# # Shortened start-up of the adaLN kernel: earlier `ones` and `ct` signals, the first modulation-weight load in two pieces, fewer warm-up matmuls, block 1's first statistics pass split around the first sigmoid of block 0

A Trainium2 kernel in raw Bass, reviewed for correctness before it was run.

## The reference

~~~python
import numpy as np
import jax
import jax.numpy as jnp
def _softmax(x, axis=-1):
    return jax.nn.softmax(x, axis=axis)
def _gelu(x):
    return jax.nn.gelu(x, approximate=True)
def _silu(x):
    return jax.nn.silu(x)
def _sigmoid(x):
    return jax.nn.sigmoid(x)
def _layernorm(x, axis=-1, eps=1e-05):
    m = jnp.mean(x, axis=axis, keepdims=True)
    v = jnp.var(x, axis=axis, keepdims=True)
    return (x - m) / jnp.sqrt(v + eps)
def _scatter_add(tgt, idx, src, axis=0):
    return tgt.at[idx].add(src)
def _segment_sum(src, seg, n):
    return jax.ops.segment_sum(src, seg, n)
kernel_name = 'mk_adaln_d1_jaxref_r2_8eb56f'
def setup_inputs(seed: int=0):
    np.random.seed(seed)
    _w = jnp.asarray
    def _L0_attn_setup():
        import jax, jax.numpy as jnp
        import numpy as np
        DIM = 512
        EPS = 1e-12
        def _rmsnorm(x, gamma):
            norm = jnp.sqrt(jnp.sum(x * x, axis=-1, keepdims=True))
            scale = jnp.asarray(np.sqrt(x.shape[-1]), x.dtype)
            return x / jnp.maximum(norm, EPS) * scale * gamma
        key = jax.random.key(seed)
        k1, k2, k3 = jax.random.split(key, 3)
        b, n, d = (2, 2048, DIM)
        x = jax.random.normal(k1, (b, n, d), dtype=jnp.float32)
        w_qkva = jax.random.normal(k2, (3 * d, d), dtype=jnp.float32) * (1.0 / np.sqrt(d))
        gamma = jnp.ones((d,), dtype=jnp.float32)
        return {'x': x, 'gamma': gamma, 'w_qkva': w_qkva}
    _L0_attn_in = _L0_attn_setup()
    def _L0_ffn_setup():
        import jax, jax.numpy as jnp
        import numpy as np
        K = 2
        CAP_FACTOR = 1.25
        key = jax.random.key(seed)
        ks = jax.random.split(key, 6)
        B, T, C, H, E = (8, 1024, 512, 2048, 8)
        return {'x': jax.random.normal(ks[0], (B, T, C), dtype=jnp.float32), 'Wr': jax.random.normal(ks[1], (C, E), dtype=jnp.float32) * 0.02, 'W1': jax.random.normal(ks[2], (E, C, H), dtype=jnp.float32) * 0.02, 'b1': jax.random.normal(ks[3], (E, H), dtype=jnp.float32) * 0.02, 'W2': jax.random.normal(ks[4], (E, H, C), dtype=jnp.float32) * 0.02, 'b2': jax.random.normal(ks[5], (E, C), dtype=jnp.float32) * 0.02}
    _L0_ffn_in = _L0_ffn_setup()
    _L0_c = _w((lambda *s: np.random.randn(*s).astype(np.float32) * 0.05)(4, 512))
    _L0_wmod = _w((lambda *s: np.random.randn(*s).astype(np.float32) * 0.05)(512, 6 * 512) * 512 ** (-0.5))
    _d = {'L0_attn_x': _L0_attn_in['x'], 'L0_attn_gamma': _L0_attn_in['gamma'], 'L0_attn_w_qkva': _L0_attn_in['w_qkva'], 'L0_ffn_Wr': _L0_ffn_in['Wr'], 'L0_ffn_W1': _L0_ffn_in['W1'], 'L0_ffn_b1': _L0_ffn_in['b1'], 'L0_ffn_W2': _L0_ffn_in['W2'], 'L0_ffn_b2': _L0_ffn_in['b2'], 'L0_c': _L0_c, 'L0_wmod': _L0_wmod}
    _x0 = _d['L0_attn_x']
    _d['L0_attn_x'] = jax.random.normal(jax.random.fold_in(jax.random.key(seed), 1), (4, 2048, 512), dtype=_x0.dtype)
    del _x0
    return _d
def reference(L0_attn_x, L0_attn_gamma, L0_attn_w_qkva, L0_ffn_Wr, L0_ffn_W1, L0_ffn_b1, L0_ffn_W2, L0_ffn_b2, L0_c, L0_wmod):
    def _L0_attn_ref(x, gamma, w_qkva):
        import jax, jax.numpy as jnp
        import numpy as np
        DIM = 512
        EPS = 1e-12
        def _rmsnorm(x, gamma):
            norm = jnp.sqrt(jnp.sum(x * x, axis=-1, keepdims=True))
            scale = jnp.asarray(np.sqrt(x.shape[-1]), x.dtype)
            return x / jnp.maximum(norm, EPS) * scale * gamma
        d = x.shape[-1]
        xn = _rmsnorm(x, gamma)
        qkva = jnp.einsum('bnd,ed->bne', xn, w_qkva)
        q, kv, a = (qkva[..., :d], qkva[..., d:2 * d], qkva[..., 2 * d:])
        a = jax.nn.sigmoid(a)
        def binary_operator(e_i, e_j):
            a_i, kv_i = e_i
            a_j, kv_j = e_j
            return (a_j * a_i, a_j * kv_i + kv_j)
        _, kv_scan = jax.lax.associative_scan(binary_operator, (a, kv), axis=1)
        return q * kv_scan
    def _L0_ffn_ref(x, Wr, W1, b1, W2, b2):
        import jax, jax.numpy as jnp
        import numpy as np
        K = 2
        CAP_FACTOR = 1.25
        B, T, C = x.shape
        E = Wr.shape[1]
        capacity = int(T / E * CAP_FACTOR)
        probs = jax.nn.softmax(x @ Wr, axis=-1)
        topk_probs, topk_experts = jax.lax.top_k(probs, K)
        S = T * K
        e_flat = topk_experts.reshape(B, S)
        p_flat = topk_probs.reshape(B, S)
        x_rep = jnp.repeat(x, K, axis=1)
        onehot = jax.nn.one_hot(e_flat, E, dtype=jnp.int32)
        pos_all = jnp.cumsum(onehot, axis=1) - onehot
        pos = jnp.take_along_axis(pos_all, e_flat[..., None], axis=-1)[..., 0]
        keep = pos < capacity
        pos_c = jnp.minimum(pos, capacity - 1)
        b_idx = jnp.broadcast_to(jnp.arange(B)[:, None], (B, S))
        buf = jnp.zeros((E, B, capacity, C), dtype=x.dtype)
        buf = buf.at[e_flat, b_idx, pos_c].add(x_rep * keep[..., None].astype(x.dtype))
        h = jax.nn.relu(jnp.einsum('ebnc,ech->ebnh', buf, W1) + b1[:, None, None, :])
        y = jnp.einsum('ebnh,ehc->ebnc', h, W2) + b2[:, None, None, :]
        y_tok = y[e_flat, b_idx, pos_c]
        y_tok = y_tok * keep[..., None].astype(x.dtype) * p_flat[..., None]
        out = y_tok.reshape(B, T, K, C).sum(axis=2)
        return out
    x = L0_attn_x
    mod = (_silu(L0_c) @ L0_wmod).reshape(L0_c.shape[0], 6, 1, -1)
    sa, ca, ga, sb, cb, gb = (mod[:, 0], mod[:, 1], mod[:, 2], mod[:, 3], mod[:, 4], mod[:, 5])
    ga = (2 * (ga >= 0) - 1) * jnp.maximum(jnp.abs(ga), 0.25)
    gb = (2 * (gb >= 0) - 1) * jnp.maximum(jnp.abs(gb), 0.25)
    h = _layernorm(x, axis=-1) * (1 + ca) + sa
    x = x + ga * _L0_attn_ref(h, L0_attn_gamma, L0_attn_w_qkva)
    h = _layernorm(x, axis=-1) * (1 + cb) + sb
    x = x + gb * _L0_ffn_ref(h, L0_ffn_Wr, L0_ffn_W1, L0_ffn_b1, L0_ffn_W2, L0_ffn_b2)
    return x
_drawn_inputs = setup_inputs
def setup_inputs(seed=0):
    import zlib
    import numpy as np
    out = dict(_drawn_inputs(seed))
    spreads = {'L0_attn_gamma': (1.0, 0.2)}
    factors = {'L0_ffn_Wr': 4.154,
     'L0_ffn_W1': 4.39,
     'L0_ffn_b1': 8.0,
     'L0_ffn_W2': 3.63,
     'L0_ffn_b2': 26.619}
    for name, (base, spread) in spreads.items():
        noise = np.random.default_rng([zlib.crc32(name.encode()), seed]).standard_normal(out[name].shape)
        drawn = base * np.exp(spread * noise) if base else spread * noise
        out[name] = jnp.asarray(drawn.astype(out[name].dtype))
    for name, factor in factors.items():
        out[name] = (out[name] * factor).astype(out[name].dtype)
    return out
~~~

## The kernel before

This version passed the check below.

Parts that the change does not touch are left out, as marked.

~~~python
from contextlib import ExitStack
import concourse.bass as bass
from concourse import mybir
ALU = mybir.AluOpType
ACT = mybir.ActivationFunctionType
AX = mybir.AxisListType.X
F32 = mybir.dt.float32
F16 = mybir.dt.float16
I32 = mybir.dt.int32
ABSMAX = bass.bass_isa.ReduceOp.absmax
P = 128
B, T, D = 4, 2048, 512
TOKENS = B * T
KC = D // P
E = 8
H = 2048
HC = H // P
CAP = int(T / E * 1.25)
SLOTS = B * CAP
NSLOTS = E * SLOTS
BLK = 512
TB = BLK // P
NB = TOKENS // BLK
BPB = T // BLK
UNIT = 2 * CAP
UT = UNIT // P
ROW = 2 * D + 8
META = D
KEXP = 4
HID_SHIFT = 2.0 ** -9
B1_SHIFT = 2.0 ** -18
TINY = 2.0 ** -100
FAR = 1.0e6
MODW = 6 * D + 8
NCH = 14
NRT = 28
XSCALE = 16.0
BIG = 1.0e30
MOD_LINKS = 14
MOD_BANK = {0: 6, 1: 5, 2: 2, 3: 3, 4: 4, 5: 1}
ROW_DONE = {1: 1, 0: 2, 2: 3, 3: 4, 4: 5, 5: 6}
WQ_LINKS = 12
WLINKS = 20
W2_MAX = (14, 16, 18, 20)
W2_SCALE = 21
W2_HI = (24, 26, 28, 30)
W2_LO = (25, 27, 29, 31)
NP = HC // 2
PERIOD = 7
SLOT_P1, SLOT_P2, SLOT_P6, SLOT_P5, SLOT_P7, SLOT_P4, SLOT_P3 = 0, 3, 4, 6, 8, 12, 16
SLOT_R0, SLOT_R1, SLOT_H11, SLOT_R2, SLOT_H22, SLOT_Q21, SLOT_H21, SLOT_H12 = 1, 5, 5, 9, 11, 13, 14, 18
SLOT_C11, SLOT_L11, SLOT_C22, SLOT_L22, SLOT_L21, SLOT_C12, SLOT_L12 = 4, 6, 10, 12, 15, 17, 20
NSLOT = PERIOD * (NP - 1) + SLOT_L12 + 1
NLINK = 12
WARM = 48
PLAIN = 2
W2_NEXT = 6
EXPONENT = 0x7F800000
def build_program(nc, x, gamma, wq, wr, w1, b1, w2, b2, ct, wmod, out):
    xf = x.rearrange("b t d -> (b t) d")
    rows = nc.dram_tensor("slot_rows", [NSLOTS, ROW // 2], I32, kind="Internal").ap()
    mod_rows = nc.dram_tensor("mod_rows", [B, MODW], F32, kind="Internal").ap()
    with ExitStack() as ctx:
        def sb(name, shape, dt):
            return ctx.enter_context(nc.sbuf_tensor(name, shape, dt))
        def sem(name):
            return ctx.enter_context(nc.semaphore(name))
        def sems(name, n):
            return [sem(f"{name}{i}") for i in range(n)]
        reg_a = sb("reg_a", [P, 2 * KC * H], F16)
        reg_b = sb("reg_b", [P, 2 * HC * D], F16)
        reg_c = sb("reg_c", [P, 2 * HC * UNIT], F16)
        reg_d = sb("reg_d", [P, 4 * 2048], F32)
        reg_e = sb("reg_e", [P, 15392], F32)
        w1s = [reg_a[:, (1 - s) * KC * H:(2 - s) * KC * H].rearrange("p (c h) -> p c h", c=KC) for s in range(2)]
        w2s = reg_b[:, :].rearrange("p (s c d) -> p s c d", s=2, c=HC)
        hid = reg_c[:, :].rearrange("p (s c n) -> p s c n", s=2, c=HC)
        stage = reg_d[:, :].rearrange("p (q n) -> p q n", q=4)
        xbuf = reg_b[:, :].bitcast(F32).rearrange("p (s t d) -> p s t d", s=4, t=TB)
        wqs = reg_c[:, 0:8 * 3 * D].rearrange("p (s c e) -> p s c e", s=2, c=KC)
# ... lines 81 to 141 left out
        upper = sb("upper", [P, P], F16)
        ones = sb("ones", [P, P], F16)
        junk = sb("junk", [P, 3, BLK], mybir.dt.bfloat16)
        cts = sb("cts", [P, KC, B], F32)
        csig = sb("csig", [P, KC, B], F32)
        silc = sb("silc", [P, KC, B], F32)
# ... lines 148 to 204 left out
        sli = sb("sli", [P, 2, 2, TB], I32)
        idi = sb("idi", [P, TB], I32)
        idf = sb("idf", [P, TB], F32)
        ecur = sb("ecur", [P, 1], F32)
        meta = sb("meta", [P, 2, UT, 3], F32)
        midx = sb("midx", [P, 2, UT], I32)
        gt = sb("gt", [P, 3, UT], F32)
        b1r = sb("b1r", [P, HC], F32)
        b1s = sb("b1s", [P, B, HC], F32)
        wmx = sb("wmx", [P, 8], F32)
        wm = sb("wm", [P, 2, 11], F32)
        wmg = sb("wmg", [P, 2], F32)
        wex = sb("wex", [P, 2], F32)
        wsc = sb("wsc", [P, 2], F32)
        wis = sb("wis", [P, 2], F32)
        bank = [ctx.enter_context(nc.psum_tensor(f"bank{i}", [P, 512], F32)) for i in range(8)]
        bank_a, bank_kv, bank_q, bank_t, bank_r = bank[0], bank[1:3], bank[3:5], bank[5:7], bank[7]
        def turn_bank(n, t):
            return (bank[5], bank[6], bank[4], bank[7])[t] if n == NB - 1 else bank_t[t % 2]
        bank_h, bank_y = bank[0:4], [bank[4], bank[7]]
        bank_u, bank_p2, bank_v = bank[0:3], bank[6], [bank[3], bank[5]]
        s_const = sem("s_const")
        s_zrow = sem("s_zrow")
        s_cd = sem("s_cd")
        s_small = sem("s_small")
        s_wmod = sems("s_wmod", 6)
        s_wqraw = sems("s_wqraw", KC)
        s_wmax = sem("s_wmax")
        s_mod0 = sem("s_mod0")
        s_mrow1 = sem("s_mrow1")
        s_spread = sem("s_spread")
        s_pm = sem("s_pm")
        s_warm = sem("s_warm")
        s_pmt = sem("s_pmt")
        s_modc2 = sem("s_modc2")
        s_csig = sem("s_csig")
        s_silc = sem("s_silc")
        s_modmm = sem("s_modmm")
        s_dch = sem("s_dch")
        s_modw = sem("s_modw")
        s_max0 = sem("s_max0")
        s_maxt = sem("s_maxt")
        s_modc = sem("s_modc")
        s_wch0 = sem("s_wch0")
        s_gat = sem("s_gat")
        s_shb = sem("s_shb")
        s_wqhi = sem("s_wqhi")
        s_wqlo = sem("s_wqlo")
        s_init = sem("s_init")
        s_x = sems("s_xin", 4)
        s_ma = sem("s_ma")
# ... lines 256 to 363 left out
        def rt_at(q, j):
            return (BPB * NRT + 1) * q + NRT * j + NRT + 1
        def tok(ap, n):
            return ap[bass.ds(n * BLK, BLK), :].rearrange("(t p) d -> p t d", p=P)
        def fill_max(e, which):
            return 8 * (e - 1) + 2 * which
        def fill_w1(e):
            return 8 * (e - 1) + 4
        def fill_w2(e):
            return 8 * (e - 1) + 6
        def pairs_to(v):
            return NP * (v - PLAIN)
        rows16 = rows.bitcast(F16)
        def slot_cols(v):
            return rows16[bass.ds(v * UNIT, UNIT), 0:2 * D]
        def slot_meta(v):
            return rows[bass.ds(v * UNIT, UNIT), META:META + 4].rearrange("(t p) n -> p t n", p=P)
        @block.sync
        def _(sp):
            def load_x(q, j):
                sp.dma_start(xbuf[:, j, :, :], tok(xf, 4 * q + j)).then_inc(s_x[j], 16)
            def load_mod(q, k, s):
                src = mod_rows[bass.ds(q, 1), k * D:(k + 2) * D].to_broadcast([P, 2 * D])
                dst = mods[:, (0 if k == 0 else 2):(2 if k == 0 else 4), :].rearrange("p m d -> p (m d)")
                sp.dma_start(dst, src).then_inc(s, 16)
            sp.dma_start(cts[:, :, :], ct).then_inc(s_small, 16)
            sp.dma_start(gam[:, :], gamma).then_inc(s_small, 16)
            sp.dma_start(wrr[:, :, :], wr).then_inc(s_small, 16)
            wm = wmod.rearrange("(c p) n -> p c n", p=P)
            def load_wmod(m):
                dst = (stage[:, m, :] if m < 4 else wmod_hi[:, m - 4, :]).rearrange("p (c n) -> p c n", c=KC)
                sp.dma_start(dst, wm[:, :, m * D:(m + 1) * D]).then_inc(s_wmod[m], 16)
            def load_wq(c):
                sp.dma_start(wq_raw[:, c, :], wq[c * P:(c + 1) * P, :]).then_inc(s_wqraw[c], 16)
            load_wmod(1)
            load_x(0, 0)
            load_wmod(0)
            load_wq(0)
            load_wq(1)
            load_wmod(2)
            load_wq(2)
            load_wmod(3)
            load_wq(3)
            load_wmod(4)
            load_wmod(5)
            def fill(e, b):
                s0 = e * SLOTS + b * CAP
                z0 = b % 2 * (P // 2)
                half, whole = (s0, s0 + P // 2) if z0 else (s0 + 2 * P, s0)
                sp.dma_start(rows[whole:whole + 2 * P, :].rearrange("(t p) n -> p t n", p=P),
                             zrow[:, :].unsqueeze(1).to_broadcast([P, 2, ROW // 2])).then_inc(s_init, 16)
                sp.dma_start(rows[half:half + P // 2, :], zrow[z0:z0 + P // 2, :]).then_inc(s_init, 16)
            def turn_x(q, j):
                n = 4 * q + j
                wait_alone(sp, s_qkv, 12 * (n - 1))
                for t in range(TB):
                    wait_alone(sp, s_xlo, TB * n + t + 1)
                    sp.dma_start_transpose(xns[:, j % 2, :, :, t * P:(t + 1) * P].rearrange("p s c n -> p (s c) n"),
                                           xrow[:, t, :]).then_inc(s_xn, 16)
            def turn_h(q, j):
# ... lines 424 to 428 left out
            def step(q, j, i):
# ... lines 430 to 461 left out
                if i == 0:
                    for c in range(4):
                        sp.dma_start(stage[:, c, :], w1[0, c * P:(c + 1) * P, :]).then_inc(s_stg[c], 16)
                    sp.dma_start(b1r[:, :], b1[0, :, :]).then_inc(s_b1, 16)
                if has(i, -1):
# ... lines 467 to 480 left out
            def load_w2(e):
                for c in range(4):
                    wait(sp, s_wlo, 8 * e + c + 1)
                    sp.dma_start(stage[:, c, :].rearrange("p (c d) -> p c d", c=4),
                                 w2[e, c * 4 * P:(c + 1) * 4 * P, :]
                                 .rearrange("(c p) d -> p c d", p=P)).then_inc(s_stg[c], 16)
# ... lines 487 to 502 left out
            def bring_w2(e, n, f):
                for q in range(4):
                    c0 = 8 * f + 2 * q
                    bring(n + f, q, w2[e, c0 * P:(c0 + 2) * P, :].rearrange("(c p) d -> p c d", p=P))
            def next_unit(v):
                if v == PLAIN:
# ... lines 509 to 562 left out
        def _(pool):
# ... lines 564 to 615 left out
            def all_max(e, which):
# ... lines 617 to 619 left out
                else:
                    wait_alone(pool, s_nch, NLINK * (e - 1) + (8 if which else 3))
                    src = wm[:, which, 9:10]
                g.partition_all_reduce(wmg[:, which:which + 1], src, P, ABSMAX).then_inc(s_wall, 1)
            rstd1(0)
# ... lines 625 to 636 left out
            rstd2(NB - 1)
            g.partition_all_reduce(pmy[:, 1:2], pmy[:, 0:1], P, ABSMAX).then_inc(s_warm, 1)
            scatter(NB - 2)
            all_max(0, 1)
            scatter(NB - 1)
            for k in range(4):
                pool.wait_ge(s_out[k], 16 * BPB)
            for e in range(E):
                for u in range(2):
                    if e + 1 < E and u == 1:
                        all_max(e + 1, 1)
                    for t in range(UT):
                        if e + 1 < E and u == 0 and t == (2 if e else 3):
                            all_max(e + 1, 0)
                        i = UT * u + t
                        wait_alone(pool, s_yo, 2 * UT * e + i + 1)
                        g.indirect_dma_start(
                            out=out, out_offset=bass.IndirectOffsetOnAxis(ap=midx[:, u, t:t + 1], axis=0),
                            in_=yo[:, i % 2, :], in_offset=None, compute_op=ALU.add).then_inc(s_add[i % 2], 16)
                        wait(pool, s_add[i % 2], 16 * (UT * e + i // 2 + 1))
                        pool.sem_inc(s_added, 1)
        @block.scalar
        def _(act):
            a = nc.scalar
            act.sem_inc(s_hhi, 4)
            act.wait_ge(s_small, 48)
            a.activation(csig[:, :, :], cts[:, :, :], ACT.Sigmoid).then_inc(s_csig, 1)
            def stats1(q, j):
                n = 4 * q + j
                wait(act, s_x[j], 16 * (q + 1))
                for t in range(TB):
                    if t < 2:
                        wait(act, s_var1, TB * (n - 1) + t + 3)
                    else:
                        wait(act, s_sum1, TB * n + t - 1)
                    a.activation(junka[:, t % 2, :], xbuf[:, j, t, :], ACT.Copy,
                                 accum_out=sum1[:, t:t + 1]).then_inc(s_sum1, 1)
                wait(act, s_sum1, TB * n + TB)
                wait(act, s_a1, TB * n)
                a.activation(nm1[:, 0, :], sum1[:, :], ACT.Copy, scale=-1.0 / D).then_inc(s_nm1, 1)
                a.activation(nm1[:, 1, :], sum1[:, :], ACT.Copy, scale=-(float(D) ** -1.5)).then_inc(s_nm1, 1)
                wait(act, s_nm1, 2 * n + 2)
                wait(act, s_r1, n)
                for t in range(TB):
                    if t >= 2:
                        wait(act, s_var1, TB * n + t - 1)
                    a.activation(junka[:, t % 2, :], xbuf[:, j, t, :], ACT.Square, bias=nm1[:, 1, t:t + 1],
                                 scale=float(D) ** -0.5, accum_out=vs1[:, t:t + 1]).then_inc(s_var1, 1)
            def square(n):
                wait(act, s_rn, n)
                for t in range(TB):
                    wait(act, s_h1, TB * n + t + 1)
                    wait(act, s_sq, TB * n + t - 1)
                    dst = junka[:, 2, :] if t % 2 == 0 else junk[:, 0, :]
                    a.activation(dst, h1[:, t, :], ACT.Square, scale=float(D) ** -0.5 / XSCALE,
                                 accum_out=ss1[:, t:t + 1]).then_inc(s_sq, 1)
            def hi1(n):
                wait(act, s_xn, 16 * TB * n)
                wait(act, s_rn, n + 1)
                for t in range(TB):
                    a.activation(xrow[:, t, 0:D], h1[:, t, :], ACT.Copy, scale=rn1[:, t:t + 1]).then_inc(s_xhi, 1)
            def mean2(q, j):
                n = 4 * q + j
                wait(act, s_x2, TB * n + TB)
                wait(act, s_a2, TB * n)
                a.activation(nm2[:, 0, :], sum2[:, :], ACT.Copy, scale=-1.0 / D).then_inc(s_nm2, 1)
                a.activation(nm2[:, 1, :], sum2[:, :], ACT.Copy, scale=-(float(D) ** -1.5)).then_inc(s_nm2, 1)
# ... lines 704 to 721 left out
                    wait(act, s_ht, 16 * TB * (n - 1))
                for t in range(t0, t1):
                    wait(act, s_h2, TB * n + t + 1)
                    a.activation(row[:, n % 2, t, 0:D], h2[:, t, :], ACT.Copy).then_inc(s_rhi, 1)
            def sent(n):
                wait(act, s_send[n % 2], 2 * TB * 16 * (n // 2 + 1))
            stats1(0, 0)
            def mod_copy(m):
                act.wait_ge(s_modmm, ROW_DONE[m])
                if m == 5:
                    act.wait_ge(s_modc, 1)
                a.activation(modr[0:B, m * D:(m + 1) * D], bank[MOD_BANK[m]][0:B, :], ACT.Copy,
                             bias=1.0 if m == 4 else 0.0).then_inc(s_modc2, 1)
            mod_copy(0)
            act.wait_ge(s_spread, 2)
            a.activation(mods[:, 0, :], bank[0][:, :], ACT.Copy).then_inc(s_mod0, 1)
            square(0)
            hi1(0)
            act.wait_ge(s_wch0, WQ_LINKS - 4)
            for c in range(KC):
                act.wait_ge(s_wqraw[c], 16)
            for c in range(KC):
                a.activation(wqs[:, 0, c, :], wq_raw[:, c, :], ACT.Copy, scale=gsc[:, c:c + 1]).then_inc(s_wqhi, 1)
            for m in range(2, 6):
                mod_copy(m)
            stats1(0, 1)
            act.wait_ge(s_wch0, WQ_LINKS)
            def sigmoid(n, c):
                wait(act, s_qkv, 12 * n + 3 * c + 1)
                wait(act, s_scn, KC * n + c - 1)
                if n == NB - 1 and c == 0:
                    act.wait_ge(s_out[1], 16 * BPB)
                    act.wait_ge(s_a2, TB * (NB - 2))
                a.activation(sig_of(n)[:, c % 2, :], bank_a[:, :], ACT.Sigmoid, scale=iq[:, 0:1]).then_inc(s_sig, 1)
            def step(q, j, i):
                n = 4 * q + j
                if has(i, 0):
                    sigmoid(n, 0)
                if has(i, 1):
                    square(n + 1)
                if has(i, -1):
                    pq, pj = rel(q, j, -1)
                    mean2(pq, pj)
                if i == 0:
                    sigmoid(n, 1)
                if has(i, 1):
                    hi1(n + 1)
                if has(i, 0) and i > 0:
                    sigmoid(n, 1)
                if has(i, -2):
                    exps(n - 2)
                if has(i, -1):
                    var2(n - 1, 0, TB)
                if has(i, 0):
                    sigmoid(n, 2)
                    sigmoid(n, 3)
                if has(i, -1):
                    row_hi(n - 1, 0, TB)
                if has(i, 2):
                    stats1(*rel(q, j, 2))
                if 6 <= i <= 8:
                    w_hi_quarter(0, 0, i - 6)
                if i == 14:
                    w_hi_quarter(0, 0, 3)
            def w_hi_quarter(e, which, c):
# ... lines 787 to 790 left out
                else:
# ... lines 792 to 794 left out
                    d = w2s[:, 0, 4 * c:4 * c + 4, :].rearrange("p c d -> p (c d)")
                a.activation(d, stage[:, c, :], ACT.Copy, scale=wsc[:, which:which + 1]).then_inc(s_whi, 1)
            def w_hi(e, which):
                for c in range(4):
# ... lines 799 to 865 left out
            def w2_hi(e, k):
# ... lines 867 to 869 left out
                wait(act, s_mm2, 2 * UT * e + 1)
                c0 = 8 * f + 2 * q
                a.activation(w2s[:, 0, c0:c0 + 2, :], stage_q[:, q, :, :], ACT.Copy,
                             scale=wsc[:, 1:2]).then_inc(s_chi, 1)
            def w_cast(w, q, f, s):
# ... lines 875 to 899 left out
                        wait(act, s_tlo, v - PLAIN + 1)
                        for t in range(NSLOT):
                            for p in range(NP):
                                pair_step(v, p, t - PERIOD * p)
                            if u == 0 and t % PERIOD == 3 and t // PERIOD < 8:
                                w2_hi(e, t // PERIOD)
                    if u == 1 and e + 1 < E:
                        blocks_hi(e + 1, 0)
                        sums_hi(e + 1, 0)
                    if PLAIN <= v + 1 < 2 * E:
                        x_hi(v + 1)
                    if u == 1 and e + 1 < E:
                        blocks_hi(e + 1, 1)
                        sums_hi(e + 1, 1)
        @block.vector
        def _(dve):
            v_ = nc.vector
            links = [0]
            def link(ins):
                links[0] += 1
                ins.then_inc(s_dch, 1)
                dve.wait_ge(s_dch, links[0])
            dve.sem_inc(s_rt, NRT + 1)
            dve.sem_inc(s_hlo, 4)
            dve.sem_inc(s_yd, 2)
            for e in range(E):
                v_.memset(rev[:, :, e:e + 1], float(E - e)).then_inc(s_cd, 1)
                v_.memset(lim[:, e:e + 1], float(e * SLOTS + CAP)).then_inc(s_cd, 1)
                v_.memset(cm[:, e:e + 1], e * SLOTS / P).then_inc(s_cd, 1)
                v_.memset(cb[:, e:e + 1], e * SLOTS / P).then_inc(s_cd, 1)
            dve.wait_ge(s_csig, 1)
            dve.wait_ge(s_small, 48)
            v_.tensor_tensor(silc[:, :, :], csig[:, :, :], cts[:, :, :], ALU.mult).then_inc(s_silc, 1)
            v_.memset(ecur[:, :], 0.0).then_inc(s_cd, 1)
            v_.memset(ones32[:, :], 1.0).then_inc(s_cd, 1)
            v_.memset(ones[:, :], 1.0).then_inc(s_cd, 1)
            v_.memset(modr[0:B, 6 * D:MODW], 0.0).then_inc(s_cd, 1)
            dve.wait_ge(s_const, 3)
            v_.tensor_copy(idf[:, :], idi[:, :]).then_inc(s_cd, 1)
            def apply1(q, j, part):
                n = 4 * q + j
                if part == 0:
                    wait(dve, s_nm1, 2 * n + 1)
                    wait(dve, s_xlo, TB * n)
                    if j == 0:
                        wait(dve, s_ma, 16 * q)
                    for t in range(TB):
                        v_.scalar_tensor_tensor(h1[:, t, :], xbuf[:, j, t, :], nm1[:, 0, t:t + 1], mods[:, 1, :],
                                                ALU.add, ALU.mult).then_inc(s_a1, 1)
                else:
                    wait(dve, s_r1, n + 1)
                    if n == 0:
                        dve.wait_ge(s_mod0, 1)
                    for t in range(TB):
                        wait(dve, s_a1, TB * n + t + 1)
                        v_.scalar_tensor_tensor(h1[:, t, :], h1[:, t, :], rs1[:, t:t + 1], mods[:, 0, :],
                                                ALU.mult, ALU.add).then_inc(s_h1, 1)
            def lo1(n, t0=0, t1=TB):
                for t in range(t0, t1):
                    wait(dve, s_xhi, TB * n + t + 1)
                    v_.scalar_tensor_tensor(xrow[:, t, D:2 * D], h1[:, t, :], rn1[:, t:t + 1], xrow[:, t, 0:D],
# ... lines 961 to 965 left out
                    wait(dve, s_rlo, TB * n)
                    if j == 0:
                        wait(dve, s_mb, 16 * (q + 1))
                    for t in range(TB):
                        v_.scalar_tensor_tensor(h2[:, t, :], xbuf[:, j, t, :], nm2[:, 0, t:t + 1], mods[:, 3, :],
                                                ALU.add, ALU.mult).then_inc(s_a2, 1)
                else:
                    wait(dve, s_r2, n + 1)
                    for t in range(TB):
                        wait(dve, s_a2, TB * n + t + 1)
                        v_.scalar_tensor_tensor(h2[:, t, :], h2[:, t, :], rs2[:, t:t + 1], mods[:, 2, :],
                                                ALU.mult, ALU.add).then_inc(s_h2, 1)
            def add_y(n, j, t):
                wait(dve, s_t2, TB * n + t + 1)
                wait(dve, s_nm2, 2 * n)
                v_.scalar_tensor_tensor(xbuf[:, j, t, :], turn_bank(n, t)[:, :], 1.0, xbuf[:, j, t, :],
                                        ALU.mult, ALU.add, accum_out=sum2[:, t:t + 1]).then_inc(s_x2, 1)
            def pow2(lk, mx, ex, s_out, i_out):
                lk(v_.tensor_scalar(mx, mx, TINY, None, ALU.max))
                lk(v_.tensor_scalar(ex.bitcast(I32), mx.bitcast(I32), EXPONENT, None, ALU.bitwise_and))
                lk(v_.tensor_scalar(s_out.bitcast(I32), ex.bitcast(I32), -1.0, float((254 + KEXP) << 23),
                                    ALU.mult, ALU.add))
                lk(v_.tensor_scalar(i_out.bitcast(I32), ex.bitcast(I32), float(-(KEXP << 23)), None, ALU.add))
            dve.wait_ge(s_const, 5)
            v_.tensor_copy(zrow[:, :].bitcast(F32)[:, META + 3:META + 4], zid[:, :]).then_inc(s_zrow, 1)
            dve.wait_ge(s_small, 48)
            v_.tensor_reduce(mx0[:, 1:2], wrr[:, :, :].rearrange("p c e -> p (c e)"), AX, ALU.max,
                             apply_absolute_value=True).then_inc(s_max0, 1)
            v_.tensor_reduce(mx0[:, 2:3], gam[:, :], AX, ALU.max, apply_absolute_value=True).then_inc(s_max0, 1)
            def gate(m):
                gsrc = modr[0:B, m * D:(m + 1) * D]
                link(v_.tensor_scalar(modt[0:B, 0:D], gsrc, 0.0, 2.0, ALU.is_ge, ALU.mult))
                link(v_.scalar_tensor_tensor(modt[0:B, D:2 * D], gsrc, -1.0, gsrc, ALU.mult, ALU.max))
                link(v_.tensor_scalar(modt[0:B, D:2 * D], modt[0:B, D:2 * D], 0.25, None, ALU.max))
                link(v_.scalar_tensor_tensor(gsrc, modt[0:B, 0:D], -1.0, modt[0:B, D:2 * D], ALU.add, ALU.mult))
            wlinks = [0]
            def wlink(ins):
                wlinks[0] += 1
                ins.then_inc(s_wch0, 1)
                dve.wait_ge(s_wch0, wlinks[0])
            dve.wait_ge(s_modmm, ROW_DONE[1])
            v_.tensor_scalar(modr[0:B, D:2 * D], bank[MOD_BANK[1]][0:B, :], 1.0, None, ALU.add).then_inc(s_mrow1, 1)
            dve.wait_ge(s_spread, 1)
            v_.tensor_copy(mods[:, 1, :], bank[1][:, :]).then_inc(s_modc, 1)
            dve.wait_ge(s_modc, 1)
            apply1(0, 0, 0)
            def wq_max(c):
                dve.wait_ge(s_wqraw[c], 16)
                v_.tensor_reduce(mxw[:, c:c + 1], wq_raw[:, c, :], AX, ALU.max,
                                 apply_absolute_value=True).then_inc(s_wmax, 1)
            wq_max(0)
# ... lines 1017 to 1144 left out
            def step(q, j, i):
# ... lines 1146 to 1189 left out
                if 1 <= i <= 4:
                    w_max_quarter(0, 0, i - 1)
                if i == 4:
                    w_scale_head(0, 0)
                if has(i, -1):
                    apply2(pq, pj, 1)
                if i == 15:
                    w_lo(0, 0, 2)
                if has(i, 0):
                    mix(q, j, 2)
                if i == 15:
                    w_lo(0, 0, 3)
                if i == 4:
                    pm_reduce()
                if has(i, -1):
                    lo2(n - 1, pj)
                if has(i, 0):
                    mix(q, j, 3)
                if i == 0:
                    dve.wait_ge(s_modc2, 5)
                    gate(5)
                    assert links[0] == MOD_LINKS
                    for u in range(2):
                        v_.tensor_scalar(rowf[:, u, :, META + 3], idf[:, :], float((u - 2) * BLK), None,
                                         ALU.add).then_inc(s_cd, 1)
                    dve.wait_ge(s_cd, 4 * E + 7)
                if i == 4:
                    pm_copy()
                    w_scale_tail(0, 0, 7)
                    b1_scale(0)
            def w_link(e, which, k, ins):
                ins.then_inc(s_wch, 1)
                wait(dve, s_wch, WLINKS * e + 11 * which + k)
            def w_max_quarter(e, which, c):
                wait(dve, s_stg[c], 16 * (2 * e + which + 1))
                v_.tensor_reduce(wmx[:, c:c + 1], stage[:, c, :], AX, ALU.max,
                                 apply_absolute_value=True).then_inc(s_wch, 1)
            def w_scale_head(e, which):
                def lk(k, ins):
                    w_link(e, which, k, ins)
                if which == 0:
                    wait(dve, s_b1, 16 * (e + 1))
                    lk(5, v_.tensor_reduce(wmx[:, 6:7], b1r[:, :], AX, ALU.max, apply_absolute_value=True))
                    lk(6, v_.tensor_scalar(wmx[:, 4:5], wmx[:, 6:7], shmax[:, 0:1], None, ALU.mult))
                else:
                    wait(dve, s_wch, WLINKS * e + 11 * which + 4)
                lk(7 - 2 * which, v_.tensor_reduce(wmx[:, 5:6], wmx[:, 0:5 - which], AX, ALU.max))
                return 7 - 2 * which
            def w_scale_tail(e, which, k0):
                k = [k0]
                def lk(ins):
# ... lines 1241 to 1263 left out
            def w_lo(e, which, c):
# ... lines 1265 to 1269 left out
                if e == 0 and which == 1 and c == 0:
                    for k in range(4):
                        dve.wait_ge(s_out[k], 16 * BPB)
                v_.scalar_tensor_tensor(lo, stage[:, c, :], wsc[:, which:which + 1], hi,
                                        ALU.mult, ALU.subtract).then_inc(s_wlo, 1)
            def take_meta(e, u):
# ... lines 1276 to 1317 left out
            def max_piece(e, which, k):
                f, q = k // 4, k % 4
                wait(dve, s_fill[q], 16 * (fill_max(e, which) + f + 1))
                v_.tensor_reduce(wm[:, which, k:k + 1], stage_q[:, q, :, :].rearrange("p c h -> p (c h)"), AX, ALU.max,
                                 apply_absolute_value=True).then_inc(s_rel[q], 1)
            def scale_head(e, which):
                for q in range(4):
                    wait(dve, s_rel[q], fill_max(e, which) + 2)
                if which == 0:
                    wait(dve, s_b1, 16 * (e + 1))
                    n_link(e, 1, v_.tensor_reduce(wm[:, 0, 10:11], b1r[:, :], AX, ALU.max, apply_absolute_value=True))
                    n_link(e, 2, v_.tensor_scalar(wm[:, 0, 8:9], wm[:, 0, 10:11], shmax[:, 0:1], None, ALU.mult))
                    n_link(e, 3, v_.tensor_reduce(wm[:, 0, 9:10], wm[:, 0, 0:9], AX, ALU.max))
                else:
                    n_link(e, 8, v_.tensor_reduce(wm[:, 1, 9:10], wm[:, 1, 0:8], AX, ALU.max))
            def scale_tail(e, which):
                k = [8 if which else 3]
# ... lines 1335 to 1374 left out
            def w2_lo(e, k):
                f, q = k // 4, k % 4
                c0 = 8 * f + 2 * q
                wait(dve, s_chi, 8 * (e - 1) + k + 1)
                v_.scalar_tensor_tensor(w2s[:, 1, c0:c0 + 2, :], stage_q[:, q, :, :], wsc[:, 1:2],
                                        w2s[:, 0, c0:c0 + 2, :], ALU.mult, ALU.subtract).then_inc(s_rel[q], 1)
            def w_rest(w, q, f, s):
                hi, lo = (w[k][:, :, f * wide:(f + 1) * wide] for k in range(2))
# ... lines 1383 to 1504 left out
                    wait(dve, s_meta, v + 1)
                    v_.scalar_tensor_tensor(gt[:, 0, :], meta[:, u, :, 2], ecur[:, 0:1], meta[:, u, :, 0],
                                            ALU.is_equal, ALU.mult).then_inc(s_gate, 1)
                    v_.scalar_tensor_tensor(gt[:, 1, :], meta[:, u, :, 2], ecur[:, 0:1], meta[:, u, :, 1],
                                            ALU.not_equal, ALU.mult).then_inc(s_gate, 1)
                    wait(dve, s_gate, 7 * e + 3 * u + 2)
                    v_.tensor_tensor(gt[:, 2, :], gt[:, 0, :], gt[:, 1, :], ALU.add).then_inc(s_gate, 1)
                    if v < PLAIN:
                        plain_unit(u)
                    else:
                        pairs(v)
                    if u == 1 and e + 1 < E:
                        scale_head(e + 1, 1)
                    for t in range(UT):
                        beside_outputs(e, u, t)
                        outputs(e, u, t)
                        if t == 1 and v + 1 < 2 * E:
                            take_meta(e + u, 1 - u)
                wait(dve, s_gate, 7 * e + 6)
                v_.tensor_scalar(ecur[:, :], ecur[:, :], 1.0, None, ALU.add).then_inc(s_gate, 1)
                wait(dve, s_gate, 7 * e + 7)
        @block.tensor
        def _(pe):
            mm, tr = nc.tensor.matmul, nc.tensor.transpose
            pe.sem_inc(s_mm2, 1)
            pe.wait_ge(s_cd, 4 * E + 3)
            for k in range(WARM):
                mm(bank[2][:, 0:P], ones[:, :], ones[:, :], start=True, stop=True)
            pe.wait_ge(s_silc, 1)
            def mod_spread(m):
                ins = mm(bank[m][:, :], ones32[0:1, :], modr[0:1, m * D:(m + 1) * D], start=True, stop=True)
                ins.then_inc(s_spread, 1)
            def mod_mm(m, c0=0, c1=KC):
                wm = (stage[:, m, :] if m < 4 else wmod_hi[:, m - 4, :]).rearrange("p (c n) -> p c n", c=KC)
                pe.wait_ge(s_wmod[m], 16)
                for c in range(c0, c1):
                    ins = mm(bank[MOD_BANK[m]][0:B, :], silc[:, c, :], wm[:, c, :], start=c == 0, stop=c == KC - 1)
                if c1 == KC:
                    ins.then_inc(s_modmm, 1)
            mod_mm(1)
            pe.wait_ge(s_mrow1, 1)
            mod_spread(1)
            mod_mm(0)
            pe.wait_ge(s_modc2, 1)
            mod_spread(0)
            mod_mm(2)
            mod_mm(3)
            pe.wait_ge(s_const, 7)
            pe.wait_ge(s_max0, 3)
            tr(bank[7][0:3, 0:P], mx0[:, 0:3], ident32[:, :]).then_inc(s_maxt, 1)
            pe.wait_ge(s_max0, 4)
            mm(bank[7][:, P:P + 3], ones32[0:3, :], maxd[0:3, :], start=True, stop=True).then_inc(s_maxt, 1)
            mod_mm(4)
            pe.wait_ge(s_modc, 1)
            mod_mm(5)
            def turn_gate():
                pe.wait_ge(s_dch, 4)
                for c in range(KC):
                    ins = tr(bank[7][:, 256 + c * B:256 + (c + 1) * B],
                             modr[0:B, 2 * D + c * P:2 * D + (c + 1) * P], ident32[0:B, 0:B])
                ins.then_inc(s_gat, 1)
            def turn_y(q, j, t, i):
# ... lines 1567 to 1590 left out
            def positions(n, q, j):
# ... lines 1592 to 1594 left out
                for k in range(TB - 1):
                    mm(o[:, k + 1:, :], ones[:, :], mh[:, k:k + 1, :].to_broadcast([P, TB - 1 - k, E]), start=False, stop=False)
                ins = mm(o, ones[:, :], cm[:, :].unsqueeze(1).to_broadcast([P, TB, E]), start=False, stop=True)
                ins.then_inc(s_pos, 1)
            def qkv(q, j, c, kind):
# ... lines 1600 to 1767 left out
def kernel(**inputs):
# ... lines 1769 to 1773 left out
    laid = {
# ... lines 1775 to 1781 left out
        "b2": f["L0_ffn_b2"],
        "ct": np.ascontiguousarray(f["L0_c"].reshape(B, KC, P).transpose(2, 1, 0)),
        "wmod": f["L0_wmod"],
    }
    nc = bacc.Bacc("TRN2", target_bir_lowering=False, num_devices=1)
    args = [nc.dram_tensor(f"in_{k}", a.shape, mb.dt.from_np(a.dtype), kind="ExternalInput").ap() for k, a in laid.items()]
    out = nc.dram_tensor("out_0_dram", (TOKENS + P, D), mb.dt.float32, kind="ExternalOutput").ap()
# ... lines 1789 to 1792 left out
~~~

## The change

The change shortens the path to the first modulation row. `ct` and `ones` get their own semaphores, so the sigmoid and the PE warm-up no longer wait for unrelated loads and memsets, and the warm-up is halved. The weights of modulation row 1 are loaded first, as two half-size DMAs, so that the first two matmuls of that row can start while the second half arrives. On ScalarE, the square pass of block 1 moves behind the first sigmoid of block 0, so that the sigmoid is not held up by it.

~~~diff
--- before.py
+++ after.py
@@ -51,9 +51,9 @@
 SLOT_R0, SLOT_R1, SLOT_H11, SLOT_R2, SLOT_H22, SLOT_Q21, SLOT_H21, SLOT_H12 = 1, 5, 5, 9, 11, 13, 14, 18
 SLOT_C11, SLOT_L11, SLOT_C22, SLOT_L22, SLOT_L21, SLOT_C12, SLOT_L12 = 4, 6, 10, 12, 15, 17, 20
 NSLOT = PERIOD * (NP - 1) + SLOT_L12 + 1
 NLINK = 12
-WARM = 48
+WARM = 24
 PLAIN = 2
 W2_NEXT = 6
 EXPONENT = 0x7F800000
 def build_program(nc, x, gamma, wq, wr, w1, b1, w2, b2, ct, wmod, out):
@@ -226,8 +226,10 @@
         s_const = sem("s_const")
         s_zrow = sem("s_zrow")
         s_cd = sem("s_cd")
         s_small = sem("s_small")
+        s_ones = sem("s_ones")
+        s_ct = sem("s_ct")
         s_wmod = sems("s_wmod", 6)
         s_wqraw = sems("s_wqraw", KC)
         s_wmax = sem("s_wmax")
         s_mod0 = sem("s_mod0")
@@ -385,18 +387,20 @@
             def load_mod(q, k, s):
                 src = mod_rows[bass.ds(q, 1), k * D:(k + 2) * D].to_broadcast([P, 2 * D])
                 dst = mods[:, (0 if k == 0 else 2):(2 if k == 0 else 4), :].rearrange("p m d -> p (m d)")
                 sp.dma_start(dst, src).then_inc(s, 16)
-            sp.dma_start(cts[:, :, :], ct).then_inc(s_small, 16)
+            sp.dma_start(cts[:, :, :], ct).then_inc(s_ct, 16)
+            wm = wmod.rearrange("(c p) n -> p c n", p=P)
+            for k in range(2):
+                sp.dma_start(stage[:, 1, k * 2 * D:(k + 1) * 2 * D].rearrange("p (c n) -> p c n", c=2),
+                             wm[:, 2 * k:2 * k + 2, D:2 * D]).then_inc(s_wmod[1], 16)
             sp.dma_start(gam[:, :], gamma).then_inc(s_small, 16)
             sp.dma_start(wrr[:, :, :], wr).then_inc(s_small, 16)
-            wm = wmod.rearrange("(c p) n -> p c n", p=P)
             def load_wmod(m):
                 dst = (stage[:, m, :] if m < 4 else wmod_hi[:, m - 4, :]).rearrange("p (c n) -> p c n", c=KC)
                 sp.dma_start(dst, wm[:, :, m * D:(m + 1) * D]).then_inc(s_wmod[m], 16)
             def load_wq(c):
                 sp.dma_start(wq_raw[:, c, :], wq[c * P:(c + 1) * P, :]).then_inc(s_wqraw[c], 16)
-            load_wmod(1)
             load_x(0, 0)
             load_wmod(0)
             load_wq(0)
             load_wq(1)
@@ -658,11 +662,14 @@
         @block.scalar
         def _(act):
             a = nc.scalar
             act.sem_inc(s_hhi, 4)
-            act.wait_ge(s_small, 48)
+            act.wait_ge(s_ct, 16)
             a.activation(csig[:, :, :], cts[:, :, :], ACT.Sigmoid).then_inc(s_csig, 1)
             def stats1(q, j):
+                sums1(q, j)
+                squares1(q, j)
+            def sums1(q, j):
                 n = 4 * q + j
                 wait(act, s_x[j], 16 * (q + 1))
                 for t in range(TB):
                     if t < 2:
@@ -674,8 +681,10 @@
                 wait(act, s_sum1, TB * n + TB)
                 wait(act, s_a1, TB * n)
                 a.activation(nm1[:, 0, :], sum1[:, :], ACT.Copy, scale=-1.0 / D).then_inc(s_nm1, 1)
                 a.activation(nm1[:, 1, :], sum1[:, :], ACT.Copy, scale=-(float(D) ** -1.5)).then_inc(s_nm1, 1)
+            def squares1(q, j):
+                n = 4 * q + j
                 wait(act, s_nm1, 2 * n + 2)
                 wait(act, s_r1, n)
                 for t in range(TB):
                     if t >= 2:
@@ -743,9 +752,9 @@
             for c in range(KC):
                 a.activation(wqs[:, 0, c, :], wq_raw[:, c, :], ACT.Copy, scale=gsc[:, c:c + 1]).then_inc(s_wqhi, 1)
             for m in range(2, 6):
                 mod_copy(m)
-            stats1(0, 1)
+            sums1(0, 1)
             act.wait_ge(s_wch0, WQ_LINKS)
             def sigmoid(n, c):
                 wait(act, s_qkv, 12 * n + 3 * c + 1)
                 wait(act, s_scn, KC * n + c - 1)
@@ -756,8 +765,10 @@
             def step(q, j, i):
                 n = 4 * q + j
                 if has(i, 0):
                     sigmoid(n, 0)
+                if i == 0:
+                    squares1(0, 1)
                 if has(i, 1):
                     square(n + 1)
                 if has(i, -1):
                     pq, pj = rel(q, j, -1)
@@ -921,19 +932,18 @@
                 dve.wait_ge(s_dch, links[0])
             dve.sem_inc(s_rt, NRT + 1)
             dve.sem_inc(s_hlo, 4)
             dve.sem_inc(s_yd, 2)
+            v_.memset(ones[:, :], 1.0).then_inc(s_ones, 1)
             for e in range(E):
                 v_.memset(rev[:, :, e:e + 1], float(E - e)).then_inc(s_cd, 1)
                 v_.memset(lim[:, e:e + 1], float(e * SLOTS + CAP)).then_inc(s_cd, 1)
                 v_.memset(cm[:, e:e + 1], e * SLOTS / P).then_inc(s_cd, 1)
                 v_.memset(cb[:, e:e + 1], e * SLOTS / P).then_inc(s_cd, 1)
             dve.wait_ge(s_csig, 1)
-            dve.wait_ge(s_small, 48)
             v_.tensor_tensor(silc[:, :, :], csig[:, :, :], cts[:, :, :], ALU.mult).then_inc(s_silc, 1)
             v_.memset(ecur[:, :], 0.0).then_inc(s_cd, 1)
             v_.memset(ones32[:, :], 1.0).then_inc(s_cd, 1)
-            v_.memset(ones[:, :], 1.0).then_inc(s_cd, 1)
             v_.memset(modr[0:B, 6 * D:MODW], 0.0).then_inc(s_cd, 1)
             dve.wait_ge(s_const, 3)
             v_.tensor_copy(idf[:, :], idi[:, :]).then_inc(s_cd, 1)
             def apply1(q, j, part):
@@ -987,9 +997,9 @@
                                     ALU.mult, ALU.add))
                 lk(v_.tensor_scalar(i_out.bitcast(I32), ex.bitcast(I32), float(-(KEXP << 23)), None, ALU.add))
             dve.wait_ge(s_const, 5)
             v_.tensor_copy(zrow[:, :].bitcast(F32)[:, META + 3:META + 4], zid[:, :]).then_inc(s_zrow, 1)
-            dve.wait_ge(s_small, 48)
+            dve.wait_ge(s_small, 32)
             v_.tensor_reduce(mx0[:, 1:2], wrr[:, :, :].rearrange("p c e -> p (c e)"), AX, ALU.max,
                              apply_absolute_value=True).then_inc(s_max0, 1)
             v_.tensor_reduce(mx0[:, 2:3], gam[:, :], AX, ALU.max, apply_absolute_value=True).then_inc(s_max0, 1)
             def gate(m):
@@ -1211,9 +1221,9 @@
                     assert links[0] == MOD_LINKS
                     for u in range(2):
                         v_.tensor_scalar(rowf[:, u, :, META + 3], idf[:, :], float((u - 2) * BLK), None,
                                          ALU.add).then_inc(s_cd, 1)
-                    dve.wait_ge(s_cd, 4 * E + 7)
+                    dve.wait_ge(s_cd, 4 * E + 6)
                 if i == 4:
                     pm_copy()
                     w_scale_tail(0, 0, 7)
                     b1_scale(0)
@@ -1526,19 +1536,20 @@
         @block.tensor
         def _(pe):
             mm, tr = nc.tensor.matmul, nc.tensor.transpose
             pe.sem_inc(s_mm2, 1)
-            pe.wait_ge(s_cd, 4 * E + 3)
+            pe.wait_ge(s_ones, 1)
             for k in range(WARM):
                 mm(bank[2][:, 0:P], ones[:, :], ones[:, :], start=True, stop=True)
             pe.wait_ge(s_silc, 1)
             def mod_spread(m):
                 ins = mm(bank[m][:, :], ones32[0:1, :], modr[0:1, m * D:(m + 1) * D], start=True, stop=True)
                 ins.then_inc(s_spread, 1)
             def mod_mm(m, c0=0, c1=KC):
                 wm = (stage[:, m, :] if m < 4 else wmod_hi[:, m - 4, :]).rearrange("p (c n) -> p c n", c=KC)
-                pe.wait_ge(s_wmod[m], 16)
                 for c in range(c0, c1):
+                    if m == 1 or c == c0:
+                        pe.wait_ge(s_wmod[m], 16 * (c // 2 + 1) if m == 1 else 16)
                     ins = mm(bank[MOD_BANK[m]][0:B, :], silc[:, c, :], wm[:, c, :], start=c == 0, stop=c == KC - 1)
                 if c1 == KC:
                     ins.then_inc(s_modmm, 1)
             mod_mm(1)
~~~

## The check

The check is the build for the chip, then a run in the instruction-level simulator with its race detector on. The run must end, and the outputs must be finite and agree with the reference within bounds. The ways it can end:

A. it passes
B. a data race: two accesses to the same memory (SBUF, PSUM or DRAM) that nothing orders, a PSUM bank conflict among them
C. a semaphore race: a wait that different increments can meet, or an increment or clear that is not ordered with a wait and can change what the wait sees
D. deadlock or hang: instructions wait on each other for ever, whether the build finds the cycle, the simulator stops, or the run times out
E. NaN or inf turns up in an output or on the way
F. wrong values: finite, but they differ from the reference by more than the check allows
G. a read of memory that was never written or still holds another tile's data, or an access out of bounds
H. the build refuses the kernel: no space, an operand or instruction that the hardware rules do not allow, or a check of the builder such as low-precision accumulation
I. the chip stops the program with an error

## The review, before the run

**Split load of modulation row 1 (least trusted).** SP now issues two DMAs back to back, for `k in range(2)`. Each writes half of `stage[:, 1, :]` and each ends in `.then_inc(s_wmod[1], 16)`, with no wait between them.

PE waits with `pe.wait_ge(s_wmod[m], 16 * (c // 2 + 1) if m == 1 else 16)`. That is 16 before c = 0 and 1, and 32 before c = 2 and 3.

The 32 is sound, because it is the sum of everything. The 16 is not. A DMA's 16 is a sum of contributions from SDMA engines that finish independently, as the Trainium skill's "DMA: Bandwidth & Descriptors" states. It also says that two DMAs from one issuing engine do not complete in order.

With both in flight, 9 contributions from the first half and 7 from the second already make 16. The matmul for c = 0 or 1 may then read columns 0:1024 of `stage[:, 1, :]` before they have landed. At DMA granularity, the second DMA's 16 can satisfy the wait meant for the first.

Nothing else orders those reads. `s_silc` depends on `ct` only, and the old single 16-count load is gone. The visible code elsewhere gives each concurrent load its own semaphore (`s_wqraw[c]`, `s_x[j]`, `s_stg[c]`, the other `s_wmod[m]`) or waits for the full sum (`s_small`). A detector that checks which increments can meet a wait should reject this one. A simulator that completes DMAs of one queue in order might let it through.

**`s_small` and `s_ct`.** `s_small` now has two increments, from gam and wrr, and the visible wait is 32, the full sum. `s_ct` has one DMA and a wait of 16. DVE reads `cts` after `s_csig`, which ACT raises after its own wait on `s_ct`, so the order is transitive.

**`s_cd`.** The count was 32 + ecur, ones32, ones, modr, idf and two rowf = 39. Without `ones` it is 38, and the wait became `4 * E + 6`. This is correct.

**`ones`, `ones32`, `cm` on PE.** `ones` is covered by `s_ones`. PE no longer waits on `s_cd`, so `ones32` in `mod_spread(1)` relies on `s_mrow1`, raised by a later DVE instruction. The kernel already relies on in-order completion within an engine: only the last matmul of a group increments. `cm` precedes the `silc` multiply on DVE, and DVE waits for all of `s_cd` in step 0, before positions are likely to be used. This looks safe, with a small residue.

**`sums1` / `squares1`.** For n = 1, `squares1` waits for `s_nm1` 4 and `s_r1` 1. `sums1` of block 2 waits for `s_var1` 7 and 8, and the moved pass brings the total to 8. `junka` slots 0 and 1 and `nm1` have no other visible writer in between.

Deadlock check: `sigmoid(0, 0)` needs only `s_qkv` 1, which needs block 0's rows and the weights. `rstd1(1)` and `apply1(0, 1, 1)` need the moved squares. A cycle would require PE's first qkv to depend on DVE or Pool work placed behind those. The visible order does not suggest it, but part of the prologue is not shown. `square(1)` still follows the moved pass on ACT.

**Shapes and build.** `stage[:, 1, k*1024:(k+1)*1024]` viewed with c = 2 is [128, 2, 512], and it matches `wm[:, 2k:2k+2, D:2D]`. `wm` is defined before its first use on SP. Two more semaphores are unlikely to exhaust the supply.

**Numerics, PSUM.** Operands and accumulation flags are unchanged. The warm-up still writes `bank[2]`, which `mod_mm(2)` later starts afresh on the same engine. Halving `WARM` affects only timing.

Chances: A 0.13, B 0.08, C 0.71, D 0.04, E 0.01, F 0.01, G 0.01, H 0.01, I 0.00.

Forecast: C

## The result

The version failed with a semaphore race.

~~~text
SemaphoreRace: PE (I-13511) waits for semaphore $107 s_wmod1 >= 16, which can be met by SP (I-53) (incremented it to 16) and also by SP (I-54) (incremented it to 32): on hardware the wait may pass after either.
~~~

## The repair

A later version passed the same check. Against the failing version:

~~~diff
--- before.py
+++ after.py
@@ -223,18 +223,19 @@
             return (bank[5], bank[6], bank[4], bank[7])[t] if n == NB - 1 else bank_t[t % 2]
         bank_h, bank_y = bank[0:4], [bank[4], bank[7]]
         bank_u, bank_p2, bank_v = bank[0:3], bank[6], [bank[3], bank[5]]
         s_const = sem("s_const")
         s_zrow = sem("s_zrow")
         s_cd = sem("s_cd")
         s_small = sem("s_small")
         s_ones = sem("s_ones")
         s_ct = sem("s_ct")
+        s_wmod1 = sems("s_wmod1h", 2)
         s_wmod = sems("s_wmod", 6)
         s_wqraw = sems("s_wqraw", KC)
         s_wmax = sem("s_wmax")
         s_mod0 = sem("s_mod0")
         s_mrow1 = sem("s_mrow1")
         s_spread = sem("s_spread")
         s_pm = sem("s_pm")
         s_warm = sem("s_warm")
         s_pmt = sem("s_pmt")
@@ -386,19 +387,19 @@
                 sp.dma_start(xbuf[:, j, :, :], tok(xf, 4 * q + j)).then_inc(s_x[j], 16)
             def load_mod(q, k, s):
                 src = mod_rows[bass.ds(q, 1), k * D:(k + 2) * D].to_broadcast([P, 2 * D])
                 dst = mods[:, (0 if k == 0 else 2):(2 if k == 0 else 4), :].rearrange("p m d -> p (m d)")
                 sp.dma_start(dst, src).then_inc(s, 16)
             sp.dma_start(cts[:, :, :], ct).then_inc(s_ct, 16)
             wm = wmod.rearrange("(c p) n -> p c n", p=P)
             for k in range(2):
                 sp.dma_start(stage[:, 1, k * 2 * D:(k + 1) * 2 * D].rearrange("p (c n) -> p c n", c=2),
-                             wm[:, 2 * k:2 * k + 2, D:2 * D]).then_inc(s_wmod[1], 16)
+                             wm[:, 2 * k:2 * k + 2, D:2 * D]).then_inc(s_wmod1[k], 16)
             sp.dma_start(gam[:, :], gamma).then_inc(s_small, 16)
             sp.dma_start(wrr[:, :, :], wr).then_inc(s_small, 16)
             def load_wmod(m):
                 dst = (stage[:, m, :] if m < 4 else wmod_hi[:, m - 4, :]).rearrange("p (c n) -> p c n", c=KC)
                 sp.dma_start(dst, wm[:, :, m * D:(m + 1) * D]).then_inc(s_wmod[m], 16)
             def load_wq(c):
                 sp.dma_start(wq_raw[:, c, :], wq[c * P:(c + 1) * P, :]).then_inc(s_wqraw[c], 16)
             load_x(0, 0)
             load_wmod(0)
@@ -1541,20 +1542,22 @@
             for k in range(WARM):
                 mm(bank[2][:, 0:P], ones[:, :], ones[:, :], start=True, stop=True)
             pe.wait_ge(s_silc, 1)
             def mod_spread(m):
                 ins = mm(bank[m][:, :], ones32[0:1, :], modr[0:1, m * D:(m + 1) * D], start=True, stop=True)
                 ins.then_inc(s_spread, 1)
             def mod_mm(m, c0=0, c1=KC):
                 wm = (stage[:, m, :] if m < 4 else wmod_hi[:, m - 4, :]).rearrange("p (c n) -> p c n", c=KC)
                 for c in range(c0, c1):
-                    if m == 1 or c == c0:
-                        pe.wait_ge(s_wmod[m], 16 * (c // 2 + 1) if m == 1 else 16)
+                    if m == 1:
+                        pe.wait_ge(s_wmod1[c // 2], 16)
+                    elif c == c0:
+                        pe.wait_ge(s_wmod[m], 16)
                     ins = mm(bank[MOD_BANK[m]][0:B, :], silc[:, c, :], wm[:, c, :], start=c == 0, stop=c == KC - 1)
                 if c1 == KC:
                     ins.then_inc(s_modmm, 1)
             mod_mm(1)
             pe.wait_ge(s_mrow1, 1)
             mod_spread(1)
             mod_mm(0)
             pe.wait_ge(s_modc2, 1)
             mod_spread(0)
~~~

## Which parts matter

Each of these was run through the same check:

- only the part of the repair at lines 232 to 232 (from `s_wmod = sems("s_wmod", 6)`) of the failing version: failed with a semaphore race, as before
- the repair without its part at lines 395 to 395 (from `wm[:, 2 * k:2 * k + 2, D:2 * D]).then_inc(s_wmod[1], 16)`) of the failing version: deadlocked ("DeadlockException: Deadlock detected! / simulate(): machine quiescent with 48 timeline(s) still parked — deadlock: /   core 0 I-1303: parked on SemWait { wait: SyncWait { sync_type: semaphore, id: 153, ant_name: Some("s_sq"), wait_mode: sem_ge_imm, wait_value: Some(4), wait_reg: None }, receive_overhead_ns: 8 }")
- the repair without its part at lines 1550 to 1551 (from `if m == 1 or c == c0:`) of the failing version: deadlocked ("DeadlockException: Deadlock detected! / simulate(): machine quiescent with 48 timeline(s) still parked — deadlock: /   core 0 I-1303: parked on SemWait { wait: SyncWait { sync_type: semaphore, id: 153, ant_name: Some("s_sq"), wait_mode: sem_ge_imm, wait_value: Some(4), wait_reg: None }, receive_overhead_ns: 8 }")

## Why

**The fault.** Two loads share one semaphore, and the reader waits for an intermediate value of it. SP issues both halves of modulation row 1 from a two-trip loop. Trip `k` writes `stage[:, 1, k * 2 * D:(k + 1) * 2 * D]`, and both trips end in `.then_inc(s_wmod[1], 16)`. No wait stands between them, so both can be in flight together.

In `mod_mm(1)`, PE waits with `16 * (c // 2 + 1)`: 16 before c = 0 and 1, and 32 before c = 2 and 3. The author's count reads 16 as "half 0 has landed". The semaphore records only that 16 has been added in total.

Completed first, trip 0 takes the semaphore to 16 and trip 1 takes it to 32. If the order turns round, trip 1 alone meets the wait for 16. A mixture of partial completions can meet it too. Then the matmuls for c = 0 and 1 can read columns that trip 0 has not finished writing.

This is what the tool prints: the wait on `s_wmod1 >= 16` "can be met by SP (I-53) (incremented it to 16) and also by SP (I-54) (incremented it to 32)". The name `s_wmod1` is element 1 of `sems("s_wmod", 6)`, and only the two trips of that loop increment it. The wait for 32 is the full sum of both DMAs, and the message does not name it.

**The repair.** Each half gets its own semaphore, `s_wmod1 = sems("s_wmod1h", 2)`. Trip `k` increments `s_wmod1[k]`, and PE waits for `s_wmod1[c // 2]` to reach 16. Each semaphore now has one DMA, and 16 is its whole sum. For c = 2 and 3, PE has already passed the wait on half 0. This is a cure: the missing link between a wait and one particular load now exists.

**What the parts show.**
- The declaration alone left the race as before.
- Leaving out the SP part makes PE wait on `s_wmod1[0]`, which nothing increments.
- Leaving out the PE part makes PE wait on `s_wmod[1]`, which nothing increments any more.

Both of these runs deadlocked. In code order, `mod_mm(1)` comes first on PE, ahead of `mod_mm(0)`. On ACT, `mod_copy(0)` comes before `square(0)`. PE parks in `mod_mm(1)`, so `s_modmm` never reaches the 2 that `mod_copy(0)` waits for. `square(0)` then never raises `s_sq`, and the printed waiter on `s_sq` at 4 stays parked. The SP and PE parts must therefore change together, and the declaration serves them.

The repair leaves `s_ct`, `s_ones`, the `s_cd` count, `WARM` and the `sums1`/`squares1` split as they were, and that version passed. The race does not lie in them.

Keeping one semaphore and waiting for 32 before c = 0 should also remove the race, at the cost of the overlap (not run).

**Not settled.** The message does not say whether I-13511 is the wait before c = 0 or the one before c = 1. No run shows whether the race would have changed any value.

## On a chip

The fault is real on a chip: the Trainium skill's "DMA: Bandwidth & Descriptors" says that two DMAs in flight on one semaphore can pass an intermediate wait before the first has fully landed, and reports stale reads from this on trn2 in a test program. Here PE could multiply stale columns of `stage[:, 1, :]` and give a wrong modulation row with no error. How often is not shown; the warm-up matmuls and the wait on `s_silc` may give the load time to finish.

## The review in hindsight

The review was right, in both letter and place. The deciding step was to treat the two waits separately: "The 32 is sound, because it is the sum of everything. The 16 is not." It then checked that no other wait ordered the reads, and noted that the visible code gives concurrent loads separate semaphores or waits for the full sum.

One argument on a safe point was thin. For `ones32`, an order between DVE instructions was supported with a habit of PE, "only the last matmul of a group increments", which says nothing about DVE. The repaired version keeps that ordering and passed, so the check does not object to it. The argument itself did not establish it.

## What to carry to other kernels

When one DMA is cut into pieces that are in flight together, so that its consumer can start early, give each piece its own semaphore and wait for the full increment of every piece that is read, or wait only for the full sum. A wait for part of the sum does not say which of the pieces in flight has landed, because DMAs from one engine need not complete in issue order. When moving pieces to new semaphores, change the increments and the waits together: here either side alone deadlocked.
